# A change to a kernel

A Trainium2 kernel in raw Bass. Each change is traced through the code before it is run; then its result is given, and at the end why.

## The inputs

The reference program's inputs, by name, type and shape:

~~~text
L0_attn_x: float32 [2, 1024, 128]
L0_attn_Wq: float32 [128, 128]
L0_attn_Wk: float32 [128, 128]
L0_attn_Wv: float32 [128, 128]
L0_attn_q_gamma: float32 [8]
L0_attn_q_beta: float32 [8]
L0_attn_k_gamma: float32 [8]
L0_attn_k_beta: float32 [8]
L0_attn_Wo: float32 [128, 128]
L0_attn_bo: float32 [128]
L0_ffn_gate_w: float32 [16, 128]
L0_ffn_gate_b: float32 [16]
L0_ffn_We1: float32 [16, 128, 64]
L0_ffn_be1: float32 [16, 64]
L0_ffn_We2: float32 [16, 64, 128]
L0_ffn_be2: float32 [16, 128]
L0_ffn_We3: float32 [16, 128, 64]
L0_ffn_be3: float32 [16, 64]
L0_ffn_ws1: float32 [128, 128]
L0_ffn_bs1: float32 [128]
L0_ffn_ws2: float32 [128, 128]
L0_ffn_bs2: float32 [128]
L0_ffn_ws3: float32 [128, 128]
L0_ffn_bs3: float32 [128]
~~~

## The kernel

This version passes the check below. Parts that the changes do not touch are left out, as marked.

~~~python
from contextlib import ExitStack
import numpy as np
import concourse.bass as bass
from concourse import mybir
F32 = mybir.dt.float32
BF16 = mybir.dt.bfloat16
I32 = mybir.dt.int32
ALU = mybir.AluOpType
ACT = mybir.ActivationFunctionType
AX = mybir.AxisListType
P = 128
B, S, D = 2, 1024, 128
H, HD = 16, 8
E, INTER, NGRP = 16, 64, 4
CH = 512
NX = B * S // CH
TPC = CH // P
KT = S // P
G = 4
NG = H // G
NA = NX * NG
PAIRS = E // 2
UNITS = PAIRS + 1
BIAS_STEP = 1
SCALE = float(HD) ** -0.5
# ... lines 26 to 31 left out
VC = HD + 1
MASKED = -1e30
RSQRT_SEED = 0x5F3759DF
TWO_ONES = float(np.array([0x3F803F80], np.uint32).view(np.float32)[0])
P_RING, V_RING, T_RING = 6, 4, 9
ACC_BANK, Y_BANK = 7, 6
Y_LAST = "y_leave"
PAIR_BANKS = {"scores": ((0, 1), (2, 3)), "max": ((4, 5), (2, 3), (0, 1))}
SINGLE_BANKS = (6, 5, 4, 3, 2)
# ... lines 41 to 46 stand in the diff
    out.append(([[(m, 4 * c + 1, 0, 384, 128), (m, 4 * c + 3, 384, 128, 384)] for m in range(2)], (slice(0, 4, 3), slice(4, 8, 3))))
    out.append(([[(m, 4 * c + 2, 256 * m, 256, 256) for m in range(2)]], (slice(0, 8, 2),)))
    return out
def max_units_of(c):
    units = [("full", qt, [m], CH) for qt in range(TPC) for m in range(2)] if c else []
    units += [("diag", qt, [0, 1], P * (qt + 1)) for qt in range(2)]
    return units + [("diag", qt, [m], P * (qt + 1)) for qt in range(2, TPC) for m in range(2)]
def split_of(a):
    return "mneg_dve" if a < SPLIT_ON_DVE else "mneg"
def chunk_of(kind, arg):
    if kind in ("qkv", "qkv_read"):
        return arg // TPC
    return arg if kind in NUDGED else None
def unit(n):
    return (n - 1) % UNITS
FILLS_READ = {"weights": ("weights_read", "act"), "weights2": ("weights2_read", "act"), "xT": ("xT_read", "act"),
              "qkv": ("qkv_read", "act"), "wcenter": ("wcenter_read", "act"), "qkv0": ("v_read", "values"), "qT": ("qT_rest", "dve"), "kT": ("kT_rest", "dve"),
              "mturn": ("mcopy", "act"), "oT": ("oT_read", "dve"), "onT": ("onT_read", "act"),
              "proj": ("proj_read", "dve"), "x2T": ("x2T_read", "act"), "gate": ("gate_read", "dve"),
              "cT": ("cT_read", "act"), "moeV": ("moe_v", "act"), "moeU": ("moe_a", "experts"), "yturn": ("final", "dve"), "max": ("maxred", "maxima"), "scores": ("exp", "exps")}
READS = {stage: reader for stage, reader in FILLS_READ.values()}
LENGTHS = {
# ... lines 69 to 75 left out
    "dve": {"stats": 1.7, "norm0": 1.75, "norm": 3.4, "tables": 1.9, "consts": .4, "halved": .1, "products": 1.0,
            "headsum0": .38, "headsum": 1.6, "headrstd": 3.1, "rope_q": 1.7, "rope_k": 1.7, "kT_low_dve": .6,
            "qT_rest": 1.1, "kT_rest": 1.1, "maxred": .6, "oT_read": .55,
            "proj_read": .6, "norm2": 3.5, "gate_read": .45, "route1": 1.8, "route2": 3.25, "route3": 3.45, "mmin": .2,
            "mneg_dve": .4, "moe_a": .68, "moe_h_dve": .62, "final": .65},
    "pool": {"ones": .3, "xbo": 1.25, "join": .75, "rstd_pool": 6.0, "rope_pool": 6.7, "rope_join": 4.3, "mneg": .5,
             "tables_pool": 2.8, "qT_low": 1.12, "kT_low": 1.12, "mask": .55, "moe_g": 1.24, "moe_h": 1.24},
# ... lines 83 to 87 left out
LOCKING = {"tables_pool": .2, "rope_pool": 1.1, "rope_join": 1.1, "rstd_pool": .6, "mneg": .1, "qT_low": 1.1, "kT_low": 1.1, "moe_g": 1.1, "moe_h": 1.1, "xbo": 1.2}
LOCKED = ("moe_h_dve", "rope_q", "rope_k", "norm", "norm2", "headrstd", "route1", "route2", "route3")
READY_AT = {"weights": 4.5, "weights2": 4.5, "stats": 4.3, "xT": 4.6, "tables": 4.8, "qT_low": 6.0, "xbo": 9.0,
            ("norm", 1): 24.0, ("xT", 1): 20.0, ("xT", 2): 44.0, ("norm", 2): 44.0, ("xT", 3): 90.0, ("norm", 3): 90.0, ("xbo", 2): 60.0, ("xbo", 3): 100.0}
NUDGED = ("xT", "xT_read", "norm", "headsum", "rstd_pool", "rope_pool", "rope_join", "qT", "kT", "qT_lead", "kT_lead",
          "qT_rest", "kT_rest", "qT_low", "kT_low", "xbo", "norm2", "norm2_apply", "onT", "proj", "proj_read", "gate", "gate_read",
# ... lines 94 to 96 left out
def bank_options(kind):
    if kind in PAIR_BANKS:
# ... lines 99 to 109 stand in the diff
        assert (kind, arg) not in needs
        needs[kind, arg] = [q for q in after if q is not None]
        urgency[kind, arg] = key
    def stacked_last(x, which):
        return ("stack" if (x, which) != (0, 1) else "stack_act", (x, which, 2))
    def old(kind, arg, ok):
        return (kind, arg) if ok else None
# ... lines 117 to 122 left out
    add("tables", 0, -60)
    add("tables_pool", 0, -15, ("tables", 0))
    add("consts", 0, -20, ("tables", 0))
    add("halved", 0, -2, ("norm", 2))
    add("ones", 0, -40)
    add("ones", 1, -39)
    def window(lo, hi, what):
        return {stage: lo + n * (hi - lo) / len(what) for n, stage in enumerate(what)}
    for x in range(NX):
        lo, hi = PREP_WINDOWS[x]
        tiles = range(TPC * x, TPC * x + TPC)
        names = ["xT", "xT_read", "norm"] if x else ["xT", "xT_read", "stats"]
        names += [n for t in tiles for n in ((("qkv", t), ("qkv_read", t)) if x else (("qkv0", t), ("square", t), ("products", t), ("join", t), ("headsum0", t)))]
        names += (["headsum", *ROPE_OF[x]] if x else ["headrstd", "rope_q", "rope_k"]) + ["qT", "qT_lead", "qT_rest", "kT", "kT_lead", "kT_rest"]
        names += (["qT_low", "kT_low"] if x else ["kT_low_dve", "qT_low", "norm0"] + [("v_read", t) for t in tiles]) + ["xbo"]
        at = window(lo, hi, names)
        p = x - 1
        valued = [("v_read" if t < TPC else "qkv_read", t) for t in tiles]
        add("xT", x, at["xT"], old("qkv" if x > 1 else "qkv0", TPC * x - 1, x))
        add("xT_read", x, at["xT_read"], ("xT", x))
        if x:
            add("norm", x, at["norm"], ("norm" if x > 1 else "norm0", x - 1), old("headsum", x - 2, x >= 3), ("headrstd", 0) if x == 2 else None,
# ... lines 145 to 155 stand in the diff
                add("qkv0", t, at["qkv0", t], ("xT_read", 0), ("wcenter_read", 0), old("qkv0", t - 1, t))
                add("square", t, at["square", t], ("qkv0", t))
                add("products", t, at["products", t], ("square", t), ("tables", 0))
                add("join", t, at["join", t], ("products", t))
                add("headsum0", t, at["headsum0", t], ("square", t))
                add("v_read", t, at["v_read", t], ("square", t), ("products", t), ("norm0", 0), ("ones", 0), old("v_read", t - 1, t))
            add("headrstd", 0, at["headrstd"], ("stats", 0), *[("headsum0", t) for t in tiles])
# ... lines 163 to 169 stand in the diff
            add(k + "T_rest", x, at[k + "T_rest"], (k + "T_lead", x))
            low = "kT_low_dve" if (x, w) == (0, 1) else k + "T_low"
            add(low, x, at[low], (k + "T_rest", x), old("qT_low", x, w and x))
            stack = "stack" if (x, w) != (0, 1) else "stack_act"
            add(stack, (x, w, 0), at[k + "T_lead"], (k + "T_lead", x),
                ("scores", banks[burst_end[first[NG * (x - 1)] - 1]]) if x >= 2 and w == 0 else None,
                old("stack", (x, 0, 2), w and x))
            add(stack, (x, w, 1), at[k + "T_rest"], (k + "T_rest", x), (stack, (x, w, 0)))
            add(stack, (x, w, 2), at[low], (low, x), (stack, (x, w, 1)))
# ... lines 179 to 193 stand in the diff
    for n, (s, i) in enumerate(banks):
# ... lines 195 to 201 stand in the diff
            add("mask", (s, i), s + i / 2, ("exp", (s, i)))
        if n == burst_end[s]:
            add("pv", s, s + PV_LAG, old("pv", s - 1, s), ("exp", (s, i)), old("v_read", TPC - 1, s == 0),
                *[("mask", (s, j)) for j in range(i + 1) if masked],
                old("leave", a - 1, k == 0 and a))
            if s + 1 == first[a + 1]:
                add("leave", a, s + 1, ("pv", s), old("oT", a - 1, a))
                add("oT", a, s + 1, ("leave", a))
                add("oT_read", a, s + 1, ("oT", a), old("onT", a // NG - 1, a >= NG and a % NG == 0), old("oT_read", a - 1, a))
    for x in range(NX):
        lo, hi = EPILOGUE_WINDOWS[x]
        names = ("onT onT_read proj proj_read norm2 norm2_apply x2T x2T_read gate gate_read gate_exp route1 route2 route3 "
                 "cT cT_read cstore").split()
        at = window(lo, hi, names)
        chain = {"onT": [("oT_read", NG * x + NG - 1)], "proj": [("weights2_read", 0)], "proj_read": [("xbo", x)],
                 "norm2": [old("norm2_apply", x - 1, x)], "norm2_apply": [old("x2T", x - 1, x)], "x2T_read": [old("moeU", (x - 2, UNITS - 1), x >= 2)],
                 "cT_read": [old("cstore", x - 1, x), old("moe_y", (x - 1, BIAS_STEP), x), ("halved", 0)],
                 }
        for n, name in enumerate(names):
            add(name, x, at[name], old(names[n - 1], x, n), *chain.get(name, []))
        add("cload", x, at["cstore"], ("cstore", x), old(WEIGHT_OF[x - 1], (x - 1, UNITS - 1), x))
        lo, hi = MOE_WINDOWS[x]
        for n in range(UNITS):
            key = lo + n * (hi - lo) / UNITS
            g = UNITS * x + n
            def back(kind, d):
                return old(kind, divmod(g - d, UNITS), g >= d)
            weighted = WEIGHT_OF[x] if n else "moe_g"
            add("moeV", (x, n), key, ("x2T_read", x), back("moeU", 1))
            add("moe_v", (x, n), key, ("halved", 0), ("moeV", (x, n)), back("moe_g", V_RING), back("moe_t", 1))
            add("moeU", (x, n), key, ("moeV", (x, n)))
            add("moe_t", (x, n), key, ("moeU", (x, n)), ("moe_v", (x, n)), back("moe_y", T_RING))
            add("moe_a", (x, n), key, ("moe_t", (x, n)), back("moe_a", 1))
            add("moe_g", (x, n), key, ("moe_a", (x, n)), back("moe_g", 1))
            if n:
                add(WEIGHT_OF[x], (x, n), key, ("moe_g", (x, n)), ("cload", x), old(WEIGHT_OF[x], (x, n - 1), n > 1))
            add("moe_y", (x, n), key, (weighted, (x, n)), back("moe_y", 1),
                old("y_leave", x - 1, n == 0 and x), old("cT_read", x, n == BIAS_STEP))
        add("y_leave", x, hi, ("moe_y", (x, UNITS - 1)), old("yturn", x - 1, x))
        add("yturn", x, hi, ("y_leave", x))
        add("final", x, hi, ("yturn", x))
        add("store", x, hi, ("final", x))
    for kind, arg in urgency:
# ... lines 245 to 255 stand in the diff
            return (1.35, .9, .45)[arg[2]]
# ... lines 257 to 263 stand in the diff
    for stage, after in needs.items():
        missing[stage] = len(after)
# ... lines 266 to 274 left out
    unread, pending = {}, {reader: [] for _, reader in FILLS_READ.values()}
    def is_free(bank, now):
        return bank not in unread and bank_free[bank] <= now
    def banks_for(kind, arg, now):
        if kind in FILLS_READ:
            return next((banks for banks in bank_options(kind) if all(is_free(q, now) for q in banks)), None)
# ... lines 281 to 286 left out
        for engine in LENGTHS:
# ... lines 288 to 347 left out
PREP_WINDOWS = ((-282.3, -241.5), (-192.9, -118.6), (269.8, 447.0), (500.9, 602.6))
EPILOGUE_WINDOWS = ((-268.0, -266.3), (-631.0, -532.6), (262.1, 401.0), (76.9, 130.6))
MOE_WINDOWS = ((52.4, 357.9), (166.5, 310.2), (303.6, 553.6), (401.9, 560.1))
# ... lines 351 to 433 left out
SPLIT_ON_DVE = NG
ROPE_OF = ((),) + (("rstd_pool", "rope_pool", "rope_join"),) * 3
MAX_WINDOWS = ((-426.8, -188.6), (-155.7, -69.0), (189.1, 416.2), (251.0, 464.3), (-462.2, -423.6), (7.8, 14.5), (28.4, 110.8),
 (-69.1, 119.7), (-103.7, 198.3), (-78.2, 218.9), (146.6, 167.7), (9.9, 134.8), (-395.5, 3.6), (42.8, 217.5),
 (164.4, 286.8), (175.8, 226.6))
# ... lines 439 to 445 stand in the diff
FILL = {key: n for n, key in enumerate(FILLS)}
FILL_BANK = list(FILL_BANKS.values())
LAST_SCORES = {a: ("scores", max(q for q in BANK_LIST if BURSTS[q[0]][0] == a)) for a in range(NA)}
POS = {stage: n for n, stage in enumerate(SCHEDULE)}
# ... lines 450 to 457 stand in the diff
            return ctx.enter_context(nc.sbuf_tensor(name, shape, dt))
        def sem(name):
            return ctx.enter_context(nc.semaphore(name))
        psum = ctx.enter_context(nc.psum_tensor("psum", [P, 8, 512], F32))
# ... lines 462 to 471 stand in the diff
        rowb = sb("rowb", [P, 4 * HD + P + E])
        gb = rowb[:, 0:4 * HD].rearrange("p (n d) -> p n d", d=HD)
        bo_b = rowb[:, 4 * HD:4 * HD + P]
        gate_bb = rowb[:, 4 * HD + P:]
        gb_rot = sb("gb_rot", [P, 4, HD])
        g_cos = sb("g_cos", [P, 2, TPC, 2, 2, HD])
        g_sin = sb("g_sin", [P, 2, TPC, 2, 2, HD])
        g_add = sb("g_add", [P, 2, TPC, 2, 2, HD])
# ... lines 480 to 485 left out
        b2 = sb("b2", [E + 1, P])
        xs = sb("xs", [P, NX, TPC, P])
        xnT = sb("xnT", [P, CH])
        stats = sb("stats", [P, TPC, 6])
# ... lines 490 to 496 left out
        qk = sb("qk", [P, TPC, 2, 2, HD, H // 2])
        sq = sb("sq", [P, TPC, 2, 2, H // 2, HD])
# ... lines 499 to 505 left out
        v_ones = sb("v_ones", [P, B, KT, H, VC])
        mx_full = sb("mx_full", [P, 2, TPC, 2, 2])
        mx_diag = sb("mx_diag", [P, 2, TPC, 2, 2])
# ... lines 509 to 530 left out
        ld_x = [sem(f"ld_x{i}") for i in range(NX)]
# ... lines 532 to 539 left out
        stacked = [sem(f"stacked{i}") for i in range(NX)]
        maxrow_in = [sem(f"maxrow_in{i}") for i in range(2)]
        stored = sem("stored")
        work_full = sem("work_full")
# ... lines 544 to 555 left out
        masked = sem("masked")
        pool_chain = sem("pool_chain")
# ... lines 558 to 563 left out
        consts = sem("consts")
        tables_ready = sem("tables_ready")
        sums_ready = sem("sums_ready")
        min_ready = sem("min_ready")
        chain = sem("chain")
        max_free = sem("max_free")
# ... lines 570 to 589 left out
        def rows(par):
            return slice(ROWS * par, ROWS * (par + 1))
        def turned(kind, arg):
            return FILL[kind, arg] + 1
        def tables_of(engine, c, chained):
            def affine(m, w, i):
                return m[:, 2 * w + i, :].unsqueeze(1).unsqueeze(1).broadcast_to([P, TPC, 2, HD])
            cos, sin = [rope[:, TPC * c:TPC * c + TPC, i, :].unsqueeze(2).broadcast_to([P, TPC, 2, HD]) for i in range(2)]
            for w in range(2):
                engine.tensor_tensor(g_cos[:, c, :, w, :, :], cos, affine(gb, w, 0), ALU.mult)
                engine.tensor_tensor(g_sin[:, c, :, w, :, :], sin, affine(gb_rot, w, 0), ALU.mult)
                engine.tensor_tensor(g_add[:, c, :, w, :, :], cos, affine(gb, w, 1), ALU.mult)
                last = engine.tensor_tensor(g_tmp[:, c, :, w, :, :], sin, affine(gb_rot, w, 1), ALU.mult)
            chained(last)
            return engine.tensor_tensor(g_add[:, c, :, :, :, :], g_add[:, c, :, :, :, :], g_tmp[:, c, :, :, :, :], ALU.add)
        def flat(m):
            return m[:, :, :, :, :, :].rearrange("p t w r a b -> p (t w r a) b")
        def heads(m):
            return m[:, :, :, :, :, :].rearrange("p t w r d m -> p (t w r) d m")
        def table(g, c):
            return g[:, c, :, :, :, :].rearrange("p t w r d -> p (t w r d)").unsqueeze(2).broadcast_to(
                [P, TPC * 4 * HD, H // 2])
        def rope_products(engine, x, chained):
# ... lines 613 to 627 stand in the diff
            if n == 1:
                engine.wait_ge(ld_combine, 32 * (x + 1))
            engine.wait_ge(gate_done, UNITS * x + n + 1)
# ... lines 631 to 637 stand in the diff
                if which == 0 and x >= 2:
                    engine.wait_ge(work_full, turned(*LAST_SCORES[NG * (x - 1) - 1]))
# ... lines 640 to 650 left out
            for t in [t for t, p in enumerate(terms) if p == part]:
                engine.dma_start(dst[t::HD], parts[:, which, part, :]).then_inc(done, 16)
        def split_maxima(engine, a, chained):
            m = mx_diag[:, a % 2, :, :, :]
            if a >= 1:
                engine.wait_ge(work_full, turned("mturn", a - 1))
            hi, lo = [negmax[:, :, :, r, :] for r in range(2)]
            chained(engine.tensor_copy(hi, m))
            engine.tensor_tensor(lo, m, hi, ALU.subtract).then_inc(neg_ready, 1)
# ... lines 660 to 663 left out
        def _(sp):
            sp.dma_start(mats[:, :, :], c_mats).then_inc(ld_attn, 16)
            sp.dma_start(rowb[:, :], vectors.partition_broadcast(P)).then_inc(ld_tabs, 16)
            sp.dma_start(tabs[:, :], c_tabs).then_inc(ld_tabs, 16)
            sp.dma_start(xs[:, 1, :, :], x_v[1]).then_inc(ld_x[1], 16)
# ... lines 669 to 671 left out
            for i in range(2, NX):
                sp.dma_start(xs[:, i, :, :], x_v[i]).then_inc(ld_x[i], 16)
            for kind, arg in SCHEDULE:
                if kind == "stack":
# ... lines 676 to 682 stand in the diff
                                     maxT[4 * par:4 * par + 4, arg % 2, :]).then_inc(maxrow_in[arg % 2], 16)
                elif kind == "cstore":
                    x = arg
                    sp.wait_ge(work_read_act, frees("act", turned("cT", x)))
                    sp.dma_start(combine_dram[x], combT[0:E, :]).then_inc(st_combine, 16)
# ... lines 688 to 696 left out
                elif kind == "store":
                    sp.wait_ge(work_read_dve, frees("dve", turned("yturn", arg)))
                    sp.dma_start(out_v[arg], xs[:, arg, :, :]).then_inc(stored, 16)
            sp.wait_ge(stored, 16 * NX)
        @block.tensor
        def _(pe):
            reads = {"act": work_read_act, "dve": work_read_dve, "experts": u_read, "maxima": max_free, "exps": exp_done,
# ... lines 704 to 716 left out
            def weights():
# ... lines 718 to 721 left out
                pe.transpose(w[:, 2 * P:3 * P], w_raw[:, 2, :], ident).then_inc(work_full, 1)
# ... lines 723 to 726 left out
            def weights2():
                w = fill("weights2", 0)
                pe.wait_ge(ld_gate, 16)
                pe.transpose(w[:, 0:P], w_raw[:, 3, :], ident)
                pe.transpose(w[:, P:P + E], gate_raw, mats[0:E, 0, 0:E]).then_inc(work_full, 1)
            def turn(kind, arg, src, tiles=TPC):
                w = fill(kind, arg)
                for t in range(tiles):
                    last = pe.transpose(w[:, t * P:(t + 1) * P], src(t), ident)
                last.then_inc(work_full, 1)
            def qkv(tile):
                x, t = tile // TPC, tile % TPC
                w = fill("qkv" if x else "qkv0", tile)
                if tile == 0:
                    pe.wait_ge(work_read_act, frees("act", turned("wcenter", 0)))
                pe.wait_ge(work_read_act, frees("act", turned("xT", x)))
                pe.matmul(w[:, 0:3 * P], xnT[:, t * P:(t + 1) * P], w_qkv[:, :], start=True, stop=True
# ... lines 744 to 750 stand in the diff
                w = wpair("max", (a, u))
                nm = len(pairs)
# ... lines 753 to 767 stand in the diff
                pe.wait_ge(neg_ready, a + 1)
                wb = w.bitcast(BF16)
                for qt in range(TPC):
                    src = negmax[:, qt, :, :, :].rearrange("p a r m -> p (a r m)")
                    last = pe.transpose(wb[0:8, qt * P:(qt + 1) * P], src, ident_bf[:, :])
                last.then_inc(work_full, 1)
# ... lines 774 to 780 stand in the diff
                    pe.wait_ge(maxrow_in[a % 2], 32 * (a // 2 + 1))
                for m, kt, col, cols, q0 in bursts_of(c)[k][0][i]:
                    for par in range(2):
                        last = pe.matmul(w[:, par, col:col + cols], k_st[rows(par), b, 2 * g + m, kt * P:(kt + 1) * P],
                                         q_st[rows(par), x % 2, 2 * g + m, q0:q0 + cols],
                                         start=True, stop=True)
                last.then_inc(work_full, 1)
# ... lines 788 to 794 stand in the diff
                    pe.wait_ge(values_read, TPC)
                if MASKS_TO[s]:
                    pe.wait_ge(masked, MASKS_TO[s])
                if k == 0 and a >= 1:
                    pe.wait_ge(o_ready, a)
                todo = [(kt, 2 * m + par, BANKS[s, i], col, cols, q0) for i, pieces in enumerate(bursts_of(c)[k][0])
                        for m, kt, col, cols, q0 in pieces for par in range(2)]
                for kt, j, n, col, cols, q0 in sorted(todo):
                    last = pe.matmul(acc[32 * j:32 * j + VC, q0:q0 + cols], v_ones[:, b, kt, G * g + j, :],
                                     probs[:, n % P_RING, j % 2, col:col + cols], start=(kt == 0),
                                     stop=(k == len(bursts_of(c)) - 1), tile_position=(0, 32 * j),
                                     skip_group_check=True)
# ... lines 807 to 835 left out
            def moe_sum(x, n):
# ... lines 837 to 843 left out
                last = pe.matmul(y, w2[:, unit(n), :], mh[:, at % T_RING, :], start=(n == 0), stop=(n == UNITS - 1),
                                 skip_group_check=True)
# ... lines 846 to 849 left out
            for kind, arg in SCHEDULE:
# ... lines 851 to 881 left out
                elif kind == "onT":
                    pe.wait_ge(work_read_dve, frees("dve", turned("oT", NG * arg + NG - 1)))
# ... lines 884 to 901 left out
        def _(act):
            act.dma_start(xs[:, 0, :, :], x_v[0]).then_inc(ld_x[0], 16)
            act.dma_start(w_raw[:, :, :], w_attn).then_inc(ld_attn, 16)
            def exp(s, i):
                n = BANKS[s, i]
                act.wait_ge(work_full, turned("scores", (s, i)))
                if n >= P_RING:
                    old = next(q for q in range(len(BURSTS)) if BANKS_TO[q] > n - P_RING)
                    act.wait_ge(pv_done, old + 1)
                act.activation(probs[:, n % P_RING, :, :], wpair("scores", (s, i)), ACT.Exp,
                               scale=SCALE).then_inc(exp_done, 1)
            def keep(kind, arg, dst, cols):
                act.wait_ge(work_full, turned(kind, arg))
# ... lines 915 to 921 stand in the diff
                    act.wait_ge(roped_ready, x - 1)
                else:
                    act.wait_ge(first_sums, TPC)
                both = w[:, 0:2 * P].rearrange("p (n d m) -> p n d m", n=4, d=HD)
                act.copy(qk[:, t, :, :, :, :].rearrange("p w r d m -> p (w r) d m"), both)
                act.activation(sq[:, t, :, :, :, :].rearrange("p w r m d -> p (w r) d m"), both, ACT.Square)
                if t == 0:
                    act.wait_ge(v_set, b + 1)
# ... lines 930 to 936 stand in the diff
                if t == 0:
                    act.wait_ge(v_set, 1)
# ... lines 939 to 942 left out
            def first_squares(t):
                act.wait_ge(work_full, turned("qkv0", t))
                both = wbank("qkv0", t)[:, 0:2 * P].rearrange("p (n d m) -> p n d m", n=4, d=HD)
                act.activation(sq[:, t, :, :, :, :].rearrange("p w r m d -> p (w r) d m"), both, ACT.Square
                               ).then_inc(squared, 1)
            def leading_part(kind, x):
                which = int(kind == "kT")
# ... lines 950 to 953 left out
            def moe_linear(x, n):
                at = UNITS * x + n
                act.wait_ge(work_full, turned("moeV", (x, n)))
                if at == 0:
                    act.wait_ge(consts, 2)
# ... lines 959 to 982 left out
            def leave(a):
                act.wait_ge(pv_done, max(s for s, (q, _) in enumerate(BURSTS) if q == a) + 1)
# ... lines 985 to 987 left out
            for kind, arg in SCHEDULE:
# ... lines 989 to 1016 left out
                elif kind == "cT_read":
                    act.wait_ge(work_full, turned("cT", arg))
                    if arg == 0:
                        act.wait_ge(consts, 2)
# ... lines 1021 to 1023 left out
                    act.copy(combT[0:E, :], wbank("cT", arg)[0:E, :]).then_inc(work_read_act, 1)
# ... lines 1025 to 1027 left out
                elif kind == "mcopy":
                    act.wait_ge(work_full, turned("mturn", arg))
                    if arg >= 2:
                        act.wait_ge(maxrow_in[arg % 2], 32 * (arg // 2))
                    act.copy(maxT[:, arg % 2, :], wbank("mturn", arg).bitcast(BF16)[0:8, 0:CH]).then_inc(work_read_act, 1)
# ... lines 1033 to 1042 left out
        def _(pool):
# ... lines 1044 to 1048 left out
            def head_rstd(x):
# ... lines 1050 to 1062 left out
                link(pool.tensor_scalar(h, h, SCALED ** -2, None, ALU.mult))
                link(pool.tensor_scalar(t, h, -10.0 / 3.0, None, ALU.add))
                link(pool.tensor_tensor(t, t, h, ALU.mult))
# ... lines 1066 to 1074 stand in the diff
            def lower_parts(kind, x):
                which = int(kind == "kT")
# ... lines 1077 to 1082 left out
            for kind, arg in SCHEDULE:
                if kind == "ones":
                    if arg:
                        blank_keys(arg)
                    pool.memset(v_ones[:, arg, :, :, HD:VC], 1.0).then_inc(v_set, 1)
# ... lines 1088 to 1091 left out
                elif kind == "xbo":
                    if arg == 0:
                        pool.wait_ge(ld_tabs, 16 * N_TABS)
                    pool.wait_ge(work_full, turned("xT", arg))
                    pool.wait_ge(norm_ready, arg + 1)
                    pool.tensor_tensor(xs[:, arg, :, :], xs[:, arg, :, :],
                                       bo_b.unsqueeze(1).broadcast_to([P, TPC, P]), ALU.add
                                       ).then_inc(xbo_ready, 1)
                elif kind == "tables_pool":
                    pool.wait_ge(tables_ready, 1)
                    link(tables_of(pool, 1, link))
                elif kind == "rstd_pool":
# ... lines 1104 to 1109 stand in the diff
                elif kind == "mneg":
                    max_split(arg)
                elif kind in ("qT_low", "kT_low"):
                    lower_parts(kind[:2], arg)
# ... lines 1114 to 1120 stand in the diff
                        v = w[:, q, :]
                        last = pool.affine_select(out=v, in_=v, compare_op=ALU.is_ge, fill=0.0, base=0,
                                                  pattern=[[0, v.shape[1]], [1, P]], channel_multiplier=-1)
                    last.then_inc(masked, 1)
# ... lines 1125 to 1133 left out
        def _(dve):
# ... lines 1135 to 1175 left out
            def head_sums(x):
                dve.wait_ge(work_read_act, frees("act", turned("qkv", TPC * x + TPC - 1)))
# ... lines 1178 to 1180 left out
            def first_products(t):
# ... lines 1182 to 1187 left out
                dst = roped[:, t, :, :, :, :].rearrange("p w r d m -> p (w r) d m")
                sin = g_sin[:, 0, t, :, :, :].rearrange("p w r d -> p (w r) d")
# ... lines 1190 to 1194 left out
            def first_head_sums(t):
                dve.wait_ge(squared, t + 1)
                n = 2 * H
                dve.tensor_reduce(ssum[:, n * t:n * t + n], sq[:, t, :, :, :, :].rearrange("p w r m d -> p (w r m) d"),
                                  AX.X, ALU.add).then_inc(first_sums, 1)
# ... lines 1200 to 1203 left out
            def first_rope(w):
                dve.wait_ge(joined, TPC)
                r = hrstd[:, :].rearrange("p (t n m) -> p t n m", t=TPC, m=H // 2)
                for par in range(2):
                    s = roped[:, :, w, par, :, :]
                    last = dve.tensor_tensor(s, s, r[:, :, 2 * w + par, :].unsqueeze(2).broadcast_to(
                        [P, TPC, HD, H // 2]), ALU.mult)
                link(last)
                for par in range(2):
                    s = roped[:, :, w, par, :, :]
                    last = dve.tensor_tensor(s, s, g_add[:, 0, :, w, par, :].unsqueeze(3).broadcast_to(
                        [P, TPC, HD, H // 2]), ALU.add)
                last.then_inc(first_roped, 1)
            def remainder(kind, x):
                which = int(kind == "kT")
# ... lines 1219 to 1226 left out
                dve.tensor_copy(parts[:, which, 1, :], resid[:, which, :]).then_inc(part_mid, 1)
            def first_lower_part():
# ... lines 1229 to 1250 stand in the diff
                if g == 0 and a:
                    dve.wait_ge(work_full, turned("onT", a // NG - 1))
                w = wbank("oT", a).rearrange("p (t j v) -> p t j v", t=TPC, j=G)
                r = rden[:, a % 2, :, :, :]
                link(dve.reciprocal(r, w[:, :, :, HD:HD + 1]))
                dst = o_norm[:, :, G * HD * g:G * HD * (g + 1)].rearrange("p t (j d) -> p t j d", j=G)
                last = dve.tensor_tensor(dst, w[:, :, :, 0:HD], r.broadcast_to([P, TPC, G, HD]), ALU.mult)
                last.then_inc(work_read_dve, 1)
            def two_largest(v, ranks, width, t, small, out_mask):
                link(dve.tensor_reduce(small[0], v, AX.X, ALU.max))
                for turn in range(2):
                    link(dve.tensor_tensor(t[0], v if turn == 0 else t[2], wide(small[0], width), ALU.is_equal))
                    link(dve.tensor_tensor(t[0], t[0], ranks, ALU.mult))
                    link(dve.tensor_reduce(small[1], t[0], AX.X, ALU.max))
                    link(dve.tensor_tensor(t[1 + 2 * turn], t[0], wide(small[1], width), ALU.is_equal))
                    if turn == 0:
                        link(dve.scalar_tensor_tensor(out=t[2], in0=t[1], scalar=3 * MASKED, in1=v,
                                                      op0=ALU.mult, op1=ALU.add))
                        link(dve.tensor_reduce(small[0], t[2], AX.X, ALU.max))
# ... lines 1270 to 1291 left out
            def route2(x):
# ... lines 1293 to 1296 left out
                link(dve.tensor_tensor(grouped(lg[:, 4, :, :]), grouped(lg[:, 3, :, :]), wide(per[0], E // NGRP), ALU.mult))
                link(dve.tensor_tensor(grouped(lg[:, 5, :, :]), grouped(lg[:, 4, :, :]), wide(per[1], E // NGRP), ALU.add))
            def route3(x):
                two_largest(lg[:, 5, :, :], rank.unsqueeze(1).broadcast_to([P, TPC, E]), E,
# ... lines 1301 to 1308 left out
            def tables():
# ... lines 1310 to 1312 left out
                tables_of(dve, 0, link).then_inc(tables_ready, 1)
# ... lines 1314 to 1316 left out
            for kind, arg in SCHEDULE:
                if kind == "tables":
# ... lines 1319 to 1325 stand in the diff
                    dve.tensor_scalar(b3h[:, :], b3, 0.5, None, ALU.mult)
                    dve.tensor_scalar(b1h[:, :], b1, 0.5, None, ALU.mult).then_inc(consts, 1)
                elif kind == "stats":
# ... lines 1329 to 1332 left out
                elif kind == "norm":
# ... lines 1334 to 1336 left out
                    elif arg == 3:
                        dve.wait_ge(work_read_act, frees("act", turned("qkv", TPC * arg - TPC - 1)))
# ... lines 1339 to 1355 left out
                elif kind == "mneg_dve":
                    dve.wait_ge(max_free, MAXES[arg, len(max_units_of(0)) - 1] + 1)
# ... lines 1358 to 1377 left out
                elif kind == "mmin":
                    m = mx_diag[:, arg % 2, :, :, :]
                    dve.wait_ge(max_free, MAXES[arg, len(max_units_of(1)) - 1] + 1)
                    dve.tensor_tensor(m, m, mx_full[:, arg % 2, :, :, :], ALU.min).then_inc(min_ready, 1)
# ... lines 1382 to 1390 left out
def shape_constants():
    f = np.float32
    ident = np.eye(P, dtype=f)
    center = (ident - np.kron(np.eye(H, dtype=f), np.full((HD, HD), 1.0 / HD, f))).astype(f)
    by_parity = np.arange(P).reshape(H // 2, 2, HD).transpose(1, 2, 0).reshape(-1)
# ... lines 1396 to 1402 stand in the diff
    sin[:, 0:HD // 2] *= -1
    rope = np.stack([cos, sin], axis=1).reshape(KT, P, 2 * HD).transpose(1, 0, 2).reshape(P, -1)
    rank = np.broadcast_to(np.arange(E, 0, -1, dtype=f), (P, E))
    return {"c_mats": np.stack([ident, center, whole_mean], axis=1), "c_tabs": np.concatenate([causal, rope, rank], axis=1)}
def laid_out(attn, ffn):
    def by_pair(w):
        return w.reshape(PAIRS, P, -1).transpose(1, 0, 2).reshape(P, -1)
    up = [np.concatenate([ffn["We" + n].transpose(1, 0, 2).reshape(D, -1), ffn["ws" + n]], axis=1) for n in "13"]
    down = np.concatenate([by_pair(ffn["We2"]), ffn["ws2"]], axis=1)
    bias = [np.concatenate([by_pair(ffn["be" + n]), ffn["bs" + n][:, None]], axis=1) for n in "13"]
    return {"x": attn["x"], "w_attn": np.stack([attn["W" + n] for n in "qkvo"], axis=1), "gate_w": ffn["gate_w"],
            "vectors": np.concatenate([attn[n] for n in ("q_gamma", "q_beta", "k_gamma", "k_beta", "bo")] + [ffn["gate_b"]]),
            "w_moe": np.concatenate(up + [down] + bias, axis=1),
            "b_moe": np.concatenate([ffn["be2"], ffn["bs2"][None]], axis=0)}
def kernel(**inputs):
# ... lines 1418 to 1420 left out
    attn, ffn = [{n[len(head):]: np.asarray(a) for n, a in inputs.items() if n.startswith(head)} for head in ("L0_attn_", "L0_ffn_")]
# ... lines 1422 to 1431 left out
~~~

## The check

Each version is built for the chip and then run in the instruction-level simulator with its race detector on. The run must end, and the outputs must be finite and agree with the reference within bounds. A version can fail by a data race, a semaphore race, a deadlock, NaN or inf, wrong values, a read of memory that it has not written, or a refusal by the build. The simulator fills memory that was never written with NaN and refuses most reads of bytes that still belong to an earlier tile.

## Change 1, to the kernel above

~~~diff
--- before.py
+++ after.py
@@ -41,6 +41,12 @@
 SCALED = .375
 NEWTON = SCALED * (1 + 8.8e-4)
 MOE_COLS = 3 * UNITS * P
+def seq_of(x):
+    return x % B
+def half_of(x):
+    return x // B
+def keys_of(x):
+    return [y for y in range(x + 1) if seq_of(y) == seq_of(x)]
 def bursts_of(c):
     out = [([[(m, kt, 0, CH, 0)] for m in range(2)], None) for kt in range(4 * c)]
     out.append(([[(m, 4 * c, 0, CH, 0)] for m in range(2)], (slice(0, 8, 4),)))
@@ -99,11 +105,11 @@
         return PAIR_BANKS[kind]
     return tuple((q,) for q in SINGLE_BANKS if q != Y_BANK or kind not in ("moeU", "moeV", "cT", "yturn"))
 def plan():
-    bursts = [(a, k) for a in range(NA) for k in range(len(bursts_of(a // NG % 2)))]
+    bursts = [(a, k) for a in range(NA) for k in range(len(bursts_of(half_of(a // NG))))]
     first = {a: min(s for s, (q, _) in enumerate(bursts) if q == a) for a in range(NA)}
     first[NA] = len(bursts)
-    banks = [(s, i) for s, (a, k) in enumerate(bursts) for i in range(len(bursts_of(a // NG % 2)[k][0]))]
-    units = [(a, u) for a in range(NA) for u in range(len(max_units_of(a // NG % 2)))]
+    banks = [(s, i) for s, (a, k) in enumerate(bursts) for i in range(len(bursts_of(half_of(a // NG))[k][0]))]
+    units = [(a, u) for a in range(NA) for u in range(len(max_units_of(half_of(a // NG))))]
     burst_end = {s: max(n for n, (q, _) in enumerate(banks) if q == s) for s in range(len(bursts))}
     needs, urgency = {}, {}
     def add(kind, arg, key, *after):
@@ -145,11 +151,11 @@
                 ("qkv_read" if x == 3 else "v_read", TPC * (x - 1) - 1) if x >= 2 else None)
             for t in tiles:
                 add("qkv", t, at["qkv", t], ("xT_read", x), old("qkv" if t > TPC else "qkv0", t - 1, t))
-                add("qkv_read", t, at["qkv_read", t], ("qkv", t), ("norm", x), ("ones", x // 2),
+                add("qkv_read", t, at["qkv_read", t], ("qkv", t), ("norm", x), ("ones", seq_of(x)),
                     (ROPE_OF[p][-1], p) if x >= 2 else ("headsum0", TPC - 1))
             add("headsum", x, at["headsum"], *[("qkv_read", t) for t in tiles], ("headrstd", 0) if x == 1 else None)
             for n, name in enumerate(ROPE_OF[x]):
-                add(name, x, at[name], ((("headsum",) + ROPE_OF[x])[n], x), ("tables_pool", 0), ("kT", p))
+                add(name, x, at[name], ((("headsum",) + ROPE_OF[x])[n], x), ("tables_pool" if half_of(x) else "tables", 0), ("kT", p))
         else:
             add("stats", 0, at["stats"])
             for t in tiles:
@@ -163,7 +169,7 @@
             add("rope_q", 0, at["rope_q"], ("headrstd", 0), *[("join", t) for t in tiles])
             add("rope_k", 0, at["rope_k"], ("rope_q", 0))
             add("norm0", 0, at["norm0"], ("stats", 0))
-        add("xbo", x, at["xbo"], ("xT", x), ("norm" if x else "stats", x))
+        add("xbo", x, at["xbo"], ("xT", x), ("norm" if x else "stats", x), ("tables_pool", 0))
         for w, k in enumerate("qk"):
             add(k + "T", x, at[k + "T"], (ROPE_OF[x][-1], x) if x else ("rope_" + k, 0), old("qT", x, w))
             add(k + "T_lead", x, at[k + "T_lead"], (k + "T", x), stacked_last(p, 1) if x else None, old("qT_lead", x, w))
@@ -179,15 +185,15 @@
     for n, (a, u) in enumerate(units):
         x = a // NG
         lo, hi = MAX_WINDOWS[a]
-        count = len(max_units_of(x % 2))
+        count = len(max_units_of(half_of(x)))
         key = lo + u * (hi - lo) / count
-        add("max", (a, u), key, ("consts", 0), *[stacked_last(y, w) for y in range(x - x % 2, x + 1) for w in range(2)],
+        add("max", (a, u), key, ("consts", 0), *[stacked_last(y, w) for y in keys_of(x) for w in range(2)],
             old("max", units[n - 1], n), old("mturn", a - 2, u == 0 and a >= 2))
         add("maxred", (a, u), key, ("max", (a, u)), old("maxred", units[n - 1], n), (split_of(a - 2), a - 2) if u == 0 and a >= 2 else None)
         if u == count - 1:
-            if x % 2:
-                add("mmin", a, hi, ("maxred", (a, u)))
-            add(split_of(a), a, hi, ("mmin", a) if x % 2 else ("maxred", (a, u)), old("mturn", a - 1, a))
+            if half_of(x):
+                add("mmin", a, hi, ("maxred", (a, u)), ("mmin", a - 1) if half_of((a - 1) // NG) else None)
+            add(split_of(a), a, hi, ("mmin", a) if half_of(x) else ("maxred", (a, u)), old("mturn", a - 1, a))
             add("mturn", a, hi, (split_of(a), a))
             add("mcopy", a, hi, ("mturn", a), old("mrow", a - 2, a >= 2))
             add("mrow", a, hi, ("mcopy", a))
@@ -195,7 +201,7 @@
         a, k = bursts[s]
         prev = banks[n - 1] if n else None
         reuse = next((q for q in range(len(bursts)) if burst_end[q] >= n - P_RING), None) if n >= P_RING else None
-        masked = bursts_of(a // NG % 2)[k][1] is not None
+        masked = bursts_of(half_of(a // NG))[k][1] is not None
         add("scores", (s, i), s + i / 2, old("scores", prev, n), old("mrow", a, k == 0 and i == 0))
         add("exp", (s, i), s + i / 2, ("scores", (s, i)), old("exp", prev, n), old("pv", reuse, reuse is not None))
         if masked:
@@ -245,11 +251,11 @@
         urgency[kind, arg] += NUDGES.get((kind, chunk_of(kind, arg)), 0.0)
     def length(kind, arg):
         if kind in ("max", "maxred"):
-            what, _, heads, keys = max_units_of(arg[0] // NG % 2)[arg[1]]
+            what, _, heads, keys = max_units_of(half_of(arg[0] // NG))[arg[1]]
             cols = len(heads) * keys
             if kind == "max":
-                return cols / 2100 + .1
-            return 2 * cols / 960 + .07 + (what == "diag") * .1 * 2 * len(heads)
+                return (cols + 2 * P * len(heads) * (what == "diag")) / 2100 + .12
+            return 2 * cols / 960 + .07
         if kind == "moe_y" and arg[1] == BIAS_STEP:
             return 1.9
         if kind in ("stack", "stack_act"):
@@ -257,7 +263,7 @@
         if kind == "ones" and arg == 1:
             return 4.0
         if kind == "pv":
-            return 1.0 if bursts[arg][1] < len(bursts_of(bursts[arg][0] // NG % 2)) - 1 else .55
+            return 1.0 if bursts[arg][1] < len(bursts_of(half_of(bursts[arg][0] // NG))) - 1 else .55
         return LENGTHS[ENGINE[kind]][kind]
     users = {stage: [] for stage in needs}
     missing, ready_at = {}, {}
@@ -439,7 +445,7 @@
 BURSTS, BANK_LIST, UNIT_LIST, SCHEDULE, FILL_BANKS = plan()
 BANKS = {key: n for n, key in enumerate(BANK_LIST)}
 BANKS_TO = {s: max(n for (q, _), n in BANKS.items() if q == s) + 1 for s in range(len(BURSTS))}
-MASKED_BANKS = [q for q in BANK_LIST if bursts_of(BURSTS[q[0]][0] // NG % 2)[BURSTS[q[0]][1]][1] is not None]
+MASKED_BANKS = [q for q in BANK_LIST if bursts_of(half_of(BURSTS[q[0]][0] // NG))[BURSTS[q[0]][1]][1] is not None]
 MASKS_TO = {s: sum(q <= s for q, _ in MASKED_BANKS) for s in range(len(BURSTS))}
 MAXES = {key: n for n, key in enumerate(UNIT_LIST)}
 FILLS = list(FILL_BANKS)
@@ -450,8 +456,7 @@
 def frees(reader, upto):
     return sum(FILLS_READ[kind][1] == reader for kind, _ in FILLS[:upto])
 def layer_kernel(nc, x, w_attn, gate_w, vectors, w_moe, b_moe, c_mats, c_tabs, out):
-    x_v = x.rearrange("b (h t p) d -> (b h) p t d", p=P, t=TPC)
-    out_v = out.rearrange("b (h t p) d -> (b h) p t d", p=P, t=TPC)
+    x_v, out_v = [[m.rearrange("b (h t p) d -> b h p t d", p=P, t=TPC)[seq_of(i), half_of(i)] for i in range(NX)] for m in (x, out)]
     combine_dram = nc.dram_tensor("combine_scratch", [NX, E, CH], F32, kind="Internal").ap()
     with ExitStack() as ctx:
         def sb(name, shape, dt=F32):
@@ -462,10 +467,11 @@
         mats = sb("mats", [P, 3, P])
         ident, center, whole_mean = [mats[:, i, :] for i in range(3)]
         ident_bf = sb("ident_bf", [P, P], BF16)
-        tabs = sb("tabs", [P, CH + KT * 2 * HD + E])
-        causal = tabs[:, 0:CH]
-        rope = tabs[:, CH:CH + KT * 2 * HD].rearrange("p (k i d) -> p k i d", i=2, d=HD)
-        rank = tabs[:, CH + KT * 2 * HD:]
+        tabs = sb("tabs", [P, P + KT * 2 * HD + E])
+        causal = tabs[:, 0:P]
+        rope = tabs[:, P:P + KT * 2 * HD].rearrange("p (k i d) -> p k i d", i=2, d=HD)
+        rank = tabs[:, P + KT * 2 * HD:]
+        causal_bf = sb("causal_bf", [P, P], BF16)
         w_raw = sb("w_raw", [P, 4, P])
         w_qkv = sb("w_qkv", [P, 3 * P])
         w_o = sb("w_o", [P, P + E])
@@ -613,15 +619,15 @@
             chained(engine.tensor_tensor(
                 heads(qk), heads(qk), hrstd[:, :].rearrange("p (n m) -> p n m", m=H // 2).unsqueeze(2).broadcast_to(
                     [P, TPC * 4, HD, H // 2]), ALU.mult))
-            engine.tensor_tensor(flat(sq), flat(qk), table(g_cos, x % 2), ALU.mult)
-            sin = g_sin[:, x % 2, :, :, :, :].rearrange("p t w r d -> p (t w r) d")
+            engine.tensor_tensor(flat(sq), flat(qk), table(g_cos, half_of(x)), ALU.mult)
+            sin = g_sin[:, half_of(x), :, :, :, :].rearrange("p t w r d -> p (t w r) d")
             for j in range(2):
                 last = engine.tensor_tensor(heads(roped)[:, :, 4 * j:4 * j + 4, :], heads(qk)[:, :, 1 - j::2, :],
                                             sin[:, :, 4 * j:4 * j + 4].unsqueeze(3).broadcast_to([P, TPC * 4, 4, H // 2]),
                                             ALU.mult)
             chained(last)
         def rope_joined(engine, x, chained):
-            chained(engine.tensor_tensor(flat(sq), flat(sq), table(g_add, x % 2), ALU.add))
+            chained(engine.tensor_tensor(flat(sq), flat(sq), table(g_add, half_of(x)), ALU.add))
             return engine.tensor_tensor(flat(roped), flat(roped), flat(sq), ALU.add)
         def weight(engine, x, n):
             u = unit(n)
@@ -631,7 +637,7 @@
             h = mh[:, (UNITS * x + n) % T_RING, :]
             engine.tensor_tensor(h, h, comb_b[:, u, :], ALU.mult).then_inc(weighted, 1)
         def stack(engine, x, which, part, done):
-            b, c = x // 2, x % 2
+            b, c = seq_of(x), half_of(x)
             terms = (TERMS_Q, TERMS_K)[which]
             dst = k_st[:, b, :, c * CH:(c + 1) * CH] if which else q_st[:, x % 2, :, :]
             if part == 0:
@@ -676,7 +682,7 @@
                     stack(sp, *arg, stacked[arg[0]])
                 elif kind == "mrow":
                     x, g = arg // NG, arg % NG
-                    b, c = x // 2, x % 2
+                    b, c = seq_of(x), half_of(x)
                     sp.wait_ge(work_read_act, frees("act", turned("mturn", arg)))
                     for par in range(2):
                         sp.dma_start(q_st[ROWS * par + KM:ROWS * (par + 1), x % 2, 2 * g:2 * g + 2, :],
@@ -744,7 +750,7 @@
                           ).then_inc(work_full, 1)
             def maxima(a, u):
                 x, g = a // NG, a % NG
-                b, c = x // 2, x % 2
+                b, c = seq_of(x), half_of(x)
                 n = MAXES[a, u]
                 what, qt, pairs, keys = max_units_of(c)[u]
                 fill("max", (a, u))
@@ -753,15 +759,20 @@
                 if n == 0:
                     pe.wait_ge(consts, 1)
                 if u == 0:
-                    for y in range(2 * b, x + 1):
+                    for y in keys_of(x):
                         wait_stacked(pe, y)
+                if what == "diag":
+                    for par in range(2):
+                        v = w[:, par, 0:nm * keys].rearrange("p (m k) -> p m k", m=nm)[:, :, keys - P:keys]
+                        pe.matmul(v, ident_bf[:, :], causal_bf[:, :].unsqueeze(1).broadcast_to([P, nm, P]),
+                                  start=True, stop=False, skip_group_check=True)
                 k0, q0 = c * CH if what == "diag" else 0, qt * P
                 for i, m in enumerate(pairs):
                     for par in range(2):
                         r = slice(ROWS * par, ROWS * par + KM)
                         last = pe.matmul(w[:, par, i * keys:(i + 1) * keys], q_st[r, x % 2, 2 * g + m, q0:q0 + P],
                                          k_st[r, b, 2 * g + m, k0:k0 + keys],
-                                         start=True, stop=True, skip_group_check=True)
+                                         start=(what == "full"), stop=True, skip_group_check=True)
                 last.then_inc(work_full, 1)
             def max_turn(a):
                 w = fill("mturn", a)
@@ -774,7 +785,7 @@
             def scores(s, i):
                 a, k = BURSTS[s]
                 x, g = a // NG, a % NG
-                b, c = x // 2, x % 2
+                b, c = seq_of(x), half_of(x)
                 fill("scores", (s, i))
                 w = wpair("scores", (s, i))
                 if k == 0 and i == 0:
@@ -788,7 +799,7 @@
             def pv(s):
                 a, k = BURSTS[s]
                 x, g = a // NG, a % NG
-                b, c = x // 2, x % 2
+                b, c = seq_of(x), half_of(x)
                 acc = bank(ACC_BANK)
                 pe.wait_ge(exp_done, BANKS_TO[s])
                 if s == 0:
@@ -915,7 +926,7 @@
                 act.copy(dst, wbank(kind, arg)[:, 0:cols]).then_inc(work_read_act, 1)
             def qkv(tile):
                 x, t = tile // TPC, tile % TPC
-                b = x // 2
+                b = seq_of(x)
                 act.wait_ge(work_full, turned("qkv", tile))
                 w = wbank("qkv", tile)
                 if x >= 2:
@@ -930,7 +941,7 @@
                     act.wait_ge(norm_ready, x + 1)
                 values(x, t, w).then_inc(work_read_act, 1)
             def values(x, t, w):
-                return act.activation(v_ones[:, x // 2, TPC * (x % 2) + t, :, 0:HD],
+                return act.activation(v_ones[:, seq_of(x), TPC * half_of(x) + t, :, 0:HD],
                                       w[:, 2 * P:3 * P].rearrange("p (h d) -> p h d", h=H), ACT.Copy,
                                       scale=rstd[:, x % 2, t:t + 1])
             def first_values(t):
@@ -1066,9 +1077,9 @@
                 link(pool.tensor_scalar(t, t, 5.0, None, ALU.add))
                 link(pool.tensor_tensor(hrstd[:, :], t, z, ALU.mult))
             def max_split(a):
-                c = a // NG % 2
+                c = half_of(a // NG)
                 if c:
-                    pool.wait_ge(min_ready, NG * (a // NG // 2) + a % NG + 1)
+                    pool.wait_ge(min_ready, sum(half_of(q // NG) for q in range(a + 1)))
                 else:
                     pool.wait_ge(max_free, MAXES[a, len(max_units_of(c)) - 1] + 1)
                 split_maxima(pool, a, link)
@@ -1104,6 +1115,7 @@
                     head_rstd(arg)
                 elif kind == "rope_pool":
                     pool.wait_ge(work_full, turned("kT", arg - 1))
+                    pool.wait_ge(tables_ready, 1)
                     rope_products(pool, arg, link)
                 elif kind == "rope_join":
                     rope_joined(pool, arg, link).then_inc(roped_ready, 1)
@@ -1114,7 +1126,7 @@
                 elif kind == "mask":
                     s, i = arg
                     a, k = BURSTS[s]
-                    blocks, n = bursts_of(a // NG % 2)[k][1], BANKS[arg]
+                    blocks, n = bursts_of(half_of(a // NG))[k][1], BANKS[arg]
                     pool.wait_ge(exp_done, n + 1)
                     w = probs[:, n % P_RING, :, :].rearrange("p a (r q) -> p (a r) q", q=P)
                     for q in blocks:
@@ -1229,22 +1241,14 @@
                 dve.wait_ge(part_mid, 2)
                 dve.tensor_tensor(parts[:, 1, 2, :], resid[:, 1, :], parts[:, 1, 1, :], ALU.subtract).then_inc(first_low, 1)
             def maxima(a, u):
-                what, qt, pairs, keys = max_units_of(a // NG % 2)[u]
+                what, qt, pairs, keys = max_units_of(half_of(a // NG))[u]
                 nm = len(pairs)
                 w = wpair("max", (a, u))[:, :, 0:nm * keys].rearrange("p a (m k) -> p a m k", m=nm)
                 dst = mx_full if what == "full" else mx_diag
                 if u == 0 and a >= 2:
                     dve.wait_ge(neg_ready, a - 1)
                 dve.wait_ge(work_full, turned("max", (a, u)))
-                if what == "full":
-                    last = dve.tensor_reduce(dst[:, a % 2, qt, :, pairs[0]:pairs[0] + nm], w, AX.X, ALU.max, negate=True)
-                else:
-                    for par in range(2):
-                        for i, m in enumerate(pairs):
-                            last = dve.tensor_tensor_reduce(
-                                w[:, par, i, :], w[:, par, i, :], causal[:, CH - keys:], -1.0, -MASKED, ALU.add,
-                                ALU.min, dst[:, a % 2, qt, par, m:m + 1])
-                last.then_inc(max_free, 1)
+                dve.tensor_reduce(dst[:, a % 2, qt, :, pairs[0]:pairs[0] + nm], w, AX.X, ALU.max, negate=True).then_inc(max_free, 1)
             def normalise(a):
                 g = a % NG
                 dve.wait_ge(work_full, turned("oT", a))
@@ -1319,7 +1323,8 @@
                     tables()
                 elif kind == "consts":
                     dve.wait_ge(ld_attn, 16 * N_ATTN)
-                    dve.tensor_copy(ident_bf[:, :], ident).then_inc(consts, 1)
+                    dve.tensor_copy(ident_bf[:, :], ident)
+                    dve.tensor_copy(causal_bf[:, :], causal).then_inc(consts, 1)
                 elif kind == "halved":
                     dve.wait_ge(ld_moe, 16 * N_MOE)
                     dve.memset(ones_col[:, :], 1.0)
@@ -1396,7 +1401,7 @@
     center = center[:, by_parity]
     whole_mean = ident - f(1.0 / P)
     q, k = np.arange(P)[:, None], np.arange(P)[None, :]
-    causal = np.concatenate([np.zeros((P, CH - P), f), np.where(k > q, f(MASKED), f(0)).astype(f)], axis=1)
+    causal = np.where(k > q, f(MASKED), f(0)).astype(f)
     di = np.arange(0, HD, 2, dtype=f) / f(HD)
     theta = np.arange(S, dtype=f)[:, None] * np.exp(-di * f(np.log(10000.0)))
     cos, sin = (np.repeat(fn(theta.astype(f)), 2, axis=1).astype(f) for fn in (np.cos, np.sin))
~~~

### Trace

1. Hunks in order.
 - `seq_of`, `half_of`, `keys_of`: chunks 0..3 become (seq, half) = (0,0), (1,0), (0,1), (1,1).
 - `plan`: burst and unit lists use `half_of`; new needs for `qkv_read`, rope, `xbo`, `max` and `mmin`; new length estimates.
 - `x_v`, `out_v`: lists of four DRAM views.
 - `tabs` narrows to `P + KT*2*HD + E` columns; `causal_bf` [128,128] bf16 is new.
 - Rope tables, `k_st` and `v_ones` uses are indexed with the new maps.
 - PE `maxima`: waits over `keys_of(x)`, a mask matmul per `par`, then `start=(what == "full")`.
 - Pool: `min_ready` count, and a `tables_ready` wait in `rope_pool`.
 - DVE: `tensor_tensor_reduce` goes, one `tensor_reduce` serves both kinds; `consts` adds a copy.
 - Host `causal` becomes [128,128].

2. DRAM views. `"b (h t p) d -> b h p t d"` indexed by `[seq_of(i), half_of(i)]` gives [128,4,128] for each i. Chunk 1 is sequence 1, rows 0..511; chunk 2 is sequence 0, rows 512..1023. `out_v` uses the same map, and `combine_dram[x]` stays per chunk. Load and store agree.

3. Burst and unit lists. For x=0,1, c=0; for x=2,3, c=1. With NG=4, a=0..7 has c=0 and a=8..15 has c=1. `BURSTS`, `MASKED_BANKS`, PE `scores`, `pv`, pool `mask` and DVE `maxima` all use `half_of(a // NG)`, so piece counts match everywhere.

4. Are the keys of x=1 safe, now that they go to `k_st[:, 1, :, 0:512]`, a part that pool `blank_keys(1)` may also touch? Its body is left out. Pool issues `blank_keys(arg)` before `pool.memset(v_ones[:, arg, ...]).then_inc(v_set, 1)`. ACT `qkv` for x=1, t=0 runs `act.wait_ge(v_set, b + 1)` with b=1, so value 2, ahead of `values(...).then_inc(work_read_act, 1)`. `head_sums` waits for the last such read, and rope, `kT`, the parts and the stack DMAs follow it. The wait of 2 therefore stands ahead of the first stack of sequence 1. For x=2 it is 1, for x=3 it is 2. The plan need `("ones", seq_of(x))` matches; `ones` 0 has key -40, ahead of -39. This closes without a cycle.

5. Values. x=0 writes `v_ones[:,0,0..3]`, x=1 `[:,1,0..3]`, x=2 `[:,0,4..7]`, x=3 `[:,1,4..7]`. `pv` for x=2 reads b=0, kt 0..7. Tiles 0..3 were covered by `wait_ge(values_read, TPC)` at s=0, and tiles 4..7 precede rope 2, stack 2, scores and `exp_done`. For x=1 the same chain covers tiles 0..3 of b=1. The ones columns are covered by the `v_set` waits of step 4.

6. `q_st` reuse. The slot is x%2. The x=2 stack into slot 0 waits for `LAST_SCORES[NG*(2-1)-1]`, the last scores of a=3, thus of x=0. For x=3 it is a=7, the last of x=1. Every max of a chunk precedes its scores through `mturn` and `maxrow_in`. Keys: PE waits for `keys_of(2)` = [0,2] and `keys_of(3)` = [1,3]; `max` needs list the same chunks. Scores come later on PE than those waits, so old and new keys are both covered.

7. Rope tables. Rope of x=1 now reads index 0, written by DVE in `tables()`. Pool waits `tables_ready` 1, incremented by the final add into `g_add`. Are `g_cos` and `g_sin` done too? They precede `chained(last)` and the add on DVE's strict FIFO, so the final increment covers them. x=2 and 3 read index 1, written by pool under `link(tables_of(pool, 1, link))`; the plan puts `tables_pool` before those ropes on pool. The extra need of `xbo` on `tables_pool` reaches only `tables`, so no cycle arises. Whether `g_tmp` overlays another buffer is in lines left out.

8. Minimum count. Pool waits `sum(half_of(q // NG) for q in range(a + 1))`: a=8 gives 1, a=11 gives 4, a=15 gives 8. `mmin` runs on DVE for a=8..15, kept in order by the new need on a-1; for a=8 that need is None and is filtered by `if q is not None`. For a=4..7 pool waits `max_free` at `MAXES[a, 5] + 1`, the c=0 unit count being 2+4=6. DVE splits a=0..3, also c=0. `neg_ready` goes from DVE to pool at a=4, where pool first waits for `mturn` 3, which itself waited for `neg_ready` 4. `mx_diag` reuse waits `neg_ready` a-1, the split of a-2. No ambiguous increment appears.

9. Who writes `causal_bf` and from what? `consts` waits `ld_attn`, yet `causal` lies in `tabs`, which arrives under `ld_tabs`. Could the copy precede the DMA? `add("consts", 0, -20, ("tables", 0))` places `tables` earlier on DVE. That stage reads `rope`, a slice of the same `tabs` tile loaded by one DMA, so the table stage already needs that DMA's full increment. Its wait line itself is left out. The old `maxima` read `causal` on DVE too. The printed ordering carries the new copy. The two copies are on a FIFO engine with the increment on the second; PE waits `consts` 1 at n=0, before the mask matmul.

10. Mask matmul operands. lhsT is `ident_bf` [128,128] bf16; rhs is [128,nm,128] bf16 with a step of 0 over nm; out is [128,nm,128] fp32. Sizes: qt=0 has nm=2, keys=128, columns 0:256. qt=1 has nm=2, keys=256, columns 128:256 and 384:512. qt=3 has nm=1, keys=512, columns 384:512. All fit one bank. The result is causal[q,k], q on partitions, as the score output `q_st` x `k_st` has it. -1e30 is finite in bf16, and zeros add nothing to visible scores.

11. Accumulation. For qt=1, par=0: `start=True` clears the bank's bits and sets columns 128:256 and 384:512. The score matmul i=0 with `start=False` covers 0:256: columns 0:128 have clear bits and are overwritten, 128:256 are added. i=1 does the same at 256:512. The Trainium skill's PSUM page states this add-or-overwrite rule and a zero region of one bank by written quadrants. par=1 is `w[:, 1]`, the other bank of the pair, so its start clears nothing of par 0. Only one mask matmul per bank starts, so no group is wiped. Full units have one pair and keep `start=True`.

12. Do row tiles collide? The score matmuls take rows `ROWS*par`, the mask takes all 128 rows. The skill warns of different row tiles of one tiling mode writing one bank. Here each bank gets the full array, then one par's row tile only, which overlaps the full array's rows. par 0 and par 1 never share a bank. It does not match the warned case, though the skill does not state the full-then-tile case outright.

13. DVE reduce. Input is `[P,2,nm,keys]`, output `[P,2,nm]`, with `negate=True`, giving -max; the old diag path gave min of -(score+mask), the same value. Every column 0:nm*keys is written before `work_full`. `max_free` rises once per unit as before, and its wait on `work_full` stands.

14. Host and space. `causal` [128,128] concatenated with rope and rank has the width of `tabs`. `tabs` loses 1536 bytes per partition, `causal_bf` adds 256, so space shrinks.

15. Weighing. No fault followed. The riskiest new accesses are the partly accumulating score matmul over the mask, closed by the written-bit rule of step 11, and the `causal_bf` copy, closed by `("tables", 0)` ahead of `consts`. What remains open is the hidden table wait, any overlay of `g_tmp`, and the scheduler's ability to place the new order. The forecast is a pass.

Verdict before the run: it passes the check (chance of passing: 81 in 100).

### Result

The version passed the check.

## Why change 1 passed

A near version failed with a data race:

~~~text
RaceCondition: Single-core race (core 0)
READ(mx_diag) without proper synchronization with prior op WRITE(mx_diag) which is DVE instruction #404, but this READ is only synchronized with DVE instructions through #403.
Prior Instruction I-5410 : DVE TensorTensor wait:S[max_free]>=90 out=[dt.float32@mx_diag_set:[[32, 128], [1, 16]]] in=[dt.float32@mx_diag_set:[[32, 128], [1, 16]], dt.float32@mx_full_set:[[32, 128], [1, 16]]] op=AluOpType.min  update:S[min_ready]++1
Current Instruction I-4456 :  PL TensorCopy wait:S[work_full]>=185 out=[dt.bfloat16@negmax_set:[[32, 128], [4, 8], [1, 2]]] in=[dt.float32@mx_diag_set:[[32, 128], [1, 16]]]  update:S[pool_chain]++1
~~~

From that version to this one:

~~~diff
--- before.py
+++ after.py
@@ -193,5 +193,5 @@
         if u == count - 1:
             if half_of(x):
-                add("mmin", a, hi, ("maxred", (a, u)))
+                add("mmin", a, hi, ("maxred", (a, u)), ("mmin", a - 1) if half_of((a - 1) // NG) else None)
             add(split_of(a), a, hi, ("mmin", a) if half_of(x) else ("maxred", (a, u)), old("mturn", a - 1, a))
             add("mturn", a, hi, (split_of(a), a))
~~~

Pool's `max_split` waits on `min_ready` by count: `sum(half_of(q // NG) for q in range(a + 1))`, so the split of a=10 waits for 3. The count names the right minimum only if DVE issues `mmin` in order of a. `("mmin", a - 1) if half_of((a - 1) // NG) else None` forces that.

The near version lacks it. Its message shows a DVE minimum waiting `max_free` >= 90. Units number 6 for each of a=0..7 and 14 for each later a, so 48 + 3·14 = 90 is a=10. The Pool TensorCopy of `mx_diag` into `negmax` was covered only through DVE #403, while this minimum is #404. Likely #403 is the minimum of a=11: its window ends at 134.8, before a=10's 167.7, so urgency favours it once both are ready. Its increment then met the count of 3. a=12 could not overtake, since its first `maxred` needs the split of a=10.

The rule comes from the code: a count below the total on a shared counter of equal increments identifies the producers that it counts only when no other producer can increment before the count is met. The old plan had no such need either, with a count by ordinal too. Only its generated `SCHEDULE`, not printed, can have kept the order there.

The trace in hindsight. The forecast was right. Step 8 decided it: it counted 1, 4 and 8 for a=8, 11 and 15, and closed the order with "kept in order by the new need on a-1", which is the line that the near version lacks. It did not work out which pair could swap, and step 15 ranked other accesses as riskier. Steps 4, 7 and 9 leaned on left-out lines: the `blank_keys` body, a possible overlay of `g_tmp`, and the wait in `tables`. The pass settles these doubts, and the placing of the new order by the scheduler, for the simulator only. Step 12's doubt about a full-array write followed by a row tile in one bank remains open for the chip (not run).

To carry over. When a wait identifies its producer by an ordinal on a shared semaphore and a planner orders the producers by urgency, check that the planner's needs chain each producer to the one before it, especially when a change regroups which items count.
